# A change to a kernel

A Trainium2 kernel in raw Bass. Each change is traced through the code before it is run; then its result is given, and at the end why.

## The inputs

From the reference program:

~~~python
kernel_name = 'mk_seq_postln_d2_jaxref_r4_8a5948'
~~~

The reference program's inputs, by name, type and shape:

~~~text
L0_attn_x: float32 [4, 1024, 256]
L0_attn_Wq: float32 [256, 256]
L0_attn_Wk: float32 [256, 256]
L0_attn_Wv: float32 [256, 512]
L0_attn_Wg: float32 [256, 512]
L0_attn_Wgk1: float32 [256, 16]
L0_attn_Wgk2: float32 [16, 256]
L0_attn_bgk2: float32 [256]
L0_attn_Wo: float32 [512, 256]
L0_attn_rms_w: float32 [128]
L0_ffn_ln_gamma: float32 [256]
L0_ffn_ln_beta: float32 [256]
L0_ffn_router_w: float32 [8, 256]
L0_ffn_gate_up_w: float32 [8, 1536, 256]
L0_ffn_down_w: float32 [8, 256, 768]
L0_ffn_shared_gate_up_w: float32 [512, 256]
L0_ffn_shared_down_w: float32 [256, 256]
L1_attn_Wq: float32 [512, 256]
L1_attn_bq: float32 [512]
L1_attn_Wk: float32 [512, 256]
L1_attn_bk: float32 [512]
L1_attn_Wv: float32 [256, 256]
L1_attn_bv: float32 [256]
L1_attn_Wo: float32 [256, 256]
L1_attn_bo: float32 [256]
L1_attn_head_norm_w: float32 [16, 16]
L1_attn_lq1: float32 [16, 16]
L1_attn_lk1: float32 [16, 16]
L1_attn_lq2: float32 [16, 16]
L1_attn_lk2: float32 [16, 16]
L1_ffn_Wr: float32 [256, 8]
L1_ffn_Wi: float32 [8, 256, 256]
L1_ffn_Wo: float32 [8, 256, 256]
~~~

## The kernel

This version passes the check below. Parts that the changes do not touch are left out, as marked.

~~~python
from collections import namedtuple
from contextlib import ExitStack
import numpy as np
import concourse.bass as bass
from concourse import mybir
F32 = mybir.dt.float32
BF16 = mybir.dt.bfloat16
F32R = mybir.dt.float32r
I32 = mybir.dt.int32
U32 = mybir.dt.uint32
NT = 71
ALU = mybir.AluOpType
ACT = mybir.ActivationFunctionType
AX = mybir.AxisListType.X
HALF = (0, 1)
# ... lines 16 to 27 left out
def leave(e, K, before):
    before.done(e)
    e.sem_inc(K.left, 1)
def clear(e, K, bank, stage):
    e.wait_ge(K.left, 5 * stage)
# ... lines 33 to 40 left out
def layernorm_stats(e, step, ST, MV, tiles):
    for i, t in enumerate(tiles):
# ... lines 43 to 52 left out
def layernorm_apply(e, K, tiles, outs):
    return [e.tensor_scalar(o, t, K.MV[:, i, 0:1], K.RS[:, i:i + 1], ALU.subtract, ALU.mult)
            for i, (t, o) in enumerate(zip(tiles, outs))]
# ... lines 56 to 58 left out
def gla(nc, A, K, PS, D, own):
    ctx = ExitStack()
    S = GLA(K.banks[0])
# ... lines 62 to 87 left out
    ST8 = sb("S", [128, 2, 2, 4, 128])
# ... lines 89 to 153 left out
    def act(e):
        def explog():
            e.preload_act_table_set("natural_log_exp_and_others")
        for t in range(9):
            u = t - 1
            bank = turned[t]
            if t == 0:
                e.wait_ge(S.g_xt0, 16)
                e.activation(XTH[:], XTS[0][:], ACT.Copy).then_inc(S.xhi, 1)
                e.wait_ge(S.g_ld_w, 64)
                for n in "qkvg":
                    e.activation(WH[n][0][:], raw[n], ACT.Copy).then_inc(S.whi, 1)
            if t < 8:
# ... lines 167 to 171 left out
                e.activation(XG[0:16, :], PS[0:16, bank[0], :], ACT.Copy).then_inc(S.xg, 1)
                explog()
                for p in HALF:
                    kb, c = bank[5 + p], slice(512 * p, 512 * p + 512)
# ... lines 176 to 185 left out
                for b in QUAD:
# ... lines 187 to 189 left out
                    e.activation(V[:, b, :], PS[:, bank[(7, 0, 5, 6)[b]], :], ACT.Copy).then_inc(S.vv, 1)
            if t > 0:
                for b in QUAD:
# ... lines 193 to 197 left out
                    e.activation(YT[:, 4 * b:4 * b + 4, :], PS[:, bank[(7, 0, 5, 6)[b]], :].rearrange("p (h s) -> p h s", h=4), ACT.Copy).then_inc(S.yt, 1)
            if t < 8:
# ... lines 200 to 209 left out
                for p in HALF:
                    for c in HALF:
                        r = slice(64 * c, 64 * c + 64)
# ... lines 213 to 217 left out
                        a = e.activation(KZ[r, c, 2 * p:2 * p + 2, :], PS[r, bank[(7, 0)[p]], :].rearrange("p (b s) -> p b s", b=2), ACT.Copy)
# ... lines 219 to 223 left out
            if t < 8:
# ... lines 225 to 230 left out
                if t < 7:
                    e.wait_ge(xt_ld[(t + 1) % 2], nth(t + 1))
                    e.wait_ge(S.pe_g, 4 * t + 4)
                    e.activation(XTH[:], XTS[(t + 1) % 2][:], ACT.Copy).then_inc(S.xhi, 1)
# ... lines 235 to 248 left out
    def dve(e):
        ln_free = [0]
        for t in range(9):
# ... lines 252 to 254 left out
            if t == 0:
                e.wait_ge(S.xhi, 1)
                e.tensor_tensor(XTL[:], XTS[0][:], XTH[:].bitcast(F32), ALU.subtract).then_inc(S.xlo, 1)
                for i, n in enumerate("qkvg"):
                    e.wait_ge(S.whi, i + 1)
                    e.tensor_tensor(WH[n][1][:], raw[n], WH[n][0][:].bitcast(F32), ALU.subtract).then_inc(S.wlo, 1)
            if t < 8:
                for p in HALF:
                    c = slice(512 * p, 512 * p + 512)
# ... lines 264 to 268 left out
                for h in HALF:
                    for hh in HALF:
                        r = slice(64 * hh, 64 * hh + 64)
# ... lines 272 to 327 left out
            if t < 8:
# ... lines 329 to 342 left out
                for b in QUAD:
                    for hd in QUAD:
                        c = slice(128 * hd, 128 * hd + 128)
# ... lines 346 to 357 left out
    def pe(e):
# ... lines 359 to 361 left out
        for t in range(9):
            u = t - 1
            bank = turned[t]
            if t < 8:
                if t == 0:
                    e.wait_ge(S.g_ld_first, 80)
                elif t > 1:
# ... lines 369 to 374 left out
                for i, (n, h) in enumerate((n, h) for n in "qk" for h in HALF):
                    if t == 0:
                        e.wait_ge(S.wlo, 1 + i // 2)
                    elif i < 2:
# ... lines 379 to 381 left out
                    c = slice(128 * h, 128 * h + 128)
# ... lines 383 to 405 left out
            if t > 0:
                for b in QUAD:
# ... lines 408 to 410 left out
                    elif b == 0:
                        e.wait_ge(S.yy, 4 * u + 4)
                    elif b == 1:
                        e.wait_ge(S.ntt, 2 * u)
                    elif b == 2:
# ... lines 416 to 571 left out
MOE = group("""m_ld_cnt m_ld_shared m_ld_we m_xr0 m_xr1 m_st0 m_st1 m_one m_y0 m_y1
    pe_snt pe_sup pe_sdn pe_cnt pe_xt pe_up0 pe_up pe_ht pe_dn
    snt ssu shs sxa lgs probs chosen gap gexp pos place te row hot wgt hots pe_idx half idx xit si hh ht yo""")
def moe(nc, A, K, PS, D, own, before):
    ctx = ExitStack()
    S = MOE(K.banks[1])
# ... lines 578 to 658 left out
    def act(e):
        leave(e, K, before)
        def turned(t):
            for k in HALF:
# ... lines 663 to 665 left out
                e.activation(SNT[:, k, :], PS[:, k, :], ACT.Copy).then_inc(S.snt, 1)
        def hidden(t):
            for n, f in enumerate((1, 0)):
# ... lines 669 to 672 left out
        def weigh(k):
            e.wait_ge(S.hot, 2 * k + 1)
            e.activation(TIL[k][:, 1], TIL[k][:, 0], ACT.Copy, scale=CNT[:, 232:233]).then_inc(S.wgt, 1)
# ... lines 676 to 689 left out
        for s in range(NT + 1):
            if s > 0:
# ... lines 692 to 695 left out
                e.activation(HB[:, 768:1536], PS[:, b0:b0 + 2, :].rearrange("p k s -> p (k s)")[:, 0:768], ACT.Copy).then_inc(S.ht, 1)
# ... lines 697 to 702 left out
    def dve(e):
        leave(e, K, before)
        v = Vector(e, own.dve)
        def hidden(t):
            for n, f in enumerate((1, 0)):
# ... lines 708 to 748 left out
        for k, oh in enumerate((C.OH, C.LG)):
# ... lines 750 to 768 left out
        def index():
            e.wait_ge(S.pe_idx, 1)
            e.tensor_copy(IDH[:], PS[:, 7, 72:144]).then_inc(S.half, 1)
            e.wait_ge(S.half, 1)
            e.scalar_tensor_tensor(out=IDH[:], in0=PS[:, 7, 0:72], scalar=128.0, in1=IDH[:], op0=ALU.mult, op1=ALU.add).then_inc(S.half, 1)
            e.wait_ge(S.half, 2)
# ... lines 775 to 832 left out
    def pe(e):
# ... lines 834 to 843 left out
        def up(t):
# ... lines 845 to 847 left out
            for n, f in enumerate((1, 0)):
# ... lines 849 to 954 left out
def rope(nc, A, K, PS, D, own, before):
    ctx = ExitStack()
    S = ROPE(K.banks[0])
# ... lines 958 to 1042 left out
    def act(e):
        leave(e, K, before)
        def bring(n):
# ... lines 1046 to 1049 left out
            if what == "turn":
                c = slice(512 * g, 512 * g + 512)
                for k in HALF:
                    e.wait_ge(S.pe_rx, 2 * g + k + 1)
                    e.activation(XH[:, k, c], PS[:, 6 + k, :], ACT.Copy).then_inc(S.r_xhi, 1)
        def high(i):
# ... lines 1056 to 1058 left out
            e.activation(PP[i % NP][:, 0, :, :], TT[i % NP][:, 0:2, :], ACT.Copy).then_inc(S.r_hi, 1)
# ... lines 1060 to 1068 left out
        for i in HALF:
            e.activation(WWH[i][:], WW[i], ACT.Copy).then_inc(S.r_wwhi, 1)
# ... lines 1071 to 1078 left out
        e.activation(CS[1][:], CS[0][:], ACT.Copy, scale=CQ[:, 1:2]).then_inc(S.r_cs, 1)
        e.wait_ge(S.r_cs, 1)
        e.activation(CS[0][:], CS[0][:], ACT.Copy, scale=CQ[:, 0:1]).then_inc(S.r_cs, 1)
        e.activation(WVH[:], WV1[:], ACT.Copy).then_inc(S.r_vhi, 1)
# ... lines 1083 to 1088 left out
    def dve(e):
        leave(e, K, before)
        def bring(n):
# ... lines 1092 to 1113 left out
            if what == "turn":
                c = slice(512 * g, 512 * g + 512)
# ... lines 1116 to 1179 left out
    def pe(e):
        leave(e, K, before)
        idn = K.IDN
        def bring(n):
            what, g, _ = feed(n)
            if what == "turn":
                for k in HALF:
                    e.wait_ge(S.r_xn, g + 1)
                    if g in (1, 7):
                        e.wait_ge(S.r_xlo, 2 * g - 1 + k)
                    elif g > 1:
                        e.wait_ge(S.r_val, 2 * (g - 2) + k + 1)
                    for i in QUAD:
                        a = e.transpose(PS[:, 6 + k, 128 * i:128 * i + 128], X[:, 4 * g + i, 128 * k:128 * k + 128], idn[:])
                    a.then_inc(S.pe_rx, 1)
        for i in HALF:
            e.wait_ge(S.r_sqw, i + 1)
            e.wait_ge(S.r_ones, 1)
            for k in HALF:
                a = e.matmul(PS[:, 4 + i, :], ONES, SQW[i][:, k, :], start=k == 0, stop=k == 1)
            a.then_inc(S.pe_sqw, 1)
        for n in range(BEFORE_K):
            bring(n)
        for i in range(32):
            b, qi, c, hf = place(i)
            ts = slice(1024 * b + 512 * hf, 1024 * b + 512 * hf + 512)
            ka = 2 * (i % 3)
            e.wait_ge(S.r_wwlo, qi + 1)
            e.wait_ge(S.r_xlo, 2 * (2 * b + hf) + 2)
            if i == 2:
                e.wait_ge(S.r_mxw, 4)
            for o in HALF:
                if i > 2:
                    e.wait_ge(S.tt, 2 * (i - 2))
                f = slice(256 * c + 128 * o, 256 * c + 128 * o + 128)
                for k in HALF:
                    a = mm3(e, PS[:, ka + o, :], WWH[qi][:, k, f], WWL[qi][:, k, f], XH[:, k, ts], XO[:, k, ts], k == 0, k == 1)
                a.then_inc(S.pe_ab, 1)
            for n in ahead(i):
                bring(n)
            if i % 4 == 3:
                j = i // 4
                for h in HALF:
                    e.wait_ge(S.r_vlo, 1)
                    if j < 5:
                        e.wait_ge(S.r_xlo, 2 * (j + 1) + h + 1)
                    elif j == 5:
                        e.wait_ge(S.r_xlo, 15 + h)
                    else:
                        e.wait_ge(S.r_val, 2 * (j - 1) + h + 1)
                    for n in HALF:
                        t0 = 512 * j + 256 * h + 128 * n
                        for k in HALF:
                            t = slice(t0, t0 + 128)
                            a = mm3(e, PS[:, 6 + h, 256 * n:256 * n + 256], XH[:, k, t], XO[:, k, t], WVH[:, k, :], WVL[:, k, :], k == 0, k == 1)
                    a.then_inc(S.pe_val, 1)
    def done(e):
        e.wait_ge(K.cleared, 2)
        e.wait_ge(S.r_lo, 32)
        e.wait_ge(S.r_val, 16)
        for z in range(NP):
            e.wait_ge(pp_st[z], 16 * ((32 - z + NP - 1) // NP))
        for s in vs_st:
            e.wait_ge(s, 64)
    return namedtuple("Stage", "pe dve act pool sp done")(pe, dve, act, pool, sp, done)
ATT = group("""a_ld_m a_ld_w a_ld_lq a_qk0 a_qk1 a_qk2 a_qk3 a_row0 a_row1 a_row2 a_row3 a_vp0 a_vp1
    pe_mx mx mxc pe_nm mhi mlow pe_sc ex sel pe_av ot0 ot1 pe_hd ohs rcp nlr hd oa sq1 sq2 ms rt osc1 osc2 pe_pj pj pe_op op mv4 rs4 xd
    ones_k lam1 lam2 lamx nlam hnw bo idb mr""")
LAG = 2
MAXUNIT = 2.0 ** 15
def attention(nc, A, K, PS, D, own, before, keep):
    ctx = ExitStack()
    S = ATT(K.banks[1])
    s4 = lambda n, s, d=F32: keep.enter_context(nc.sbuf_tensor(n, s, d))
    sb = lambda n, s, d=F32: ctx.enter_context(nc.sbuf_tensor(n, s, d))
    X = K.X
    NE = 4
    WO1 = s4("WO1", [128, 2, 256])
    BO, HN = s4("BO", [128, 256]), s4("HN", [128, 2])
    L1, L2, NL = s4("L1", [128, 16]), s4("L2", [128, 16]), s4("NL", [128, 16])
    NM = [s4(f"NM{i}", [128, 2, 2, 2, 8]) for i in range(2)]
    MP = [s4(f"MP{i}", [32, 2, 128], F16) for i in range(2)]
    MT = s4("MT", [32, 128])
    OT = s4("OT", [128, 1024])
    OA = [s4(f"OA{i}", [128, 8, 256]) for i in range(2)]
    OB = s4("OB", [128, 8, 256])
    RC = s4("RC", [128, 8, 2, 2])
    OH = [s4(f"OH{i}", [128, 8, 2, 2, 17]) for i in range(2)]
    O1, O2 = s4("O1", [128, 8, 2, 16]), s4("O2", [128, 8, 2, 16])
    MS, ML = s4("MS", [128, 128]), s4("ML", [128, 128])
    QS = [sb(f"QS{i}", [128, 2, 1024], F16) for i in range(4)]
    KS = [sb(f"KS{i}", [128, 2, 1024], F16) for i in range(4)]
    VP = [sb(f"VP{i}", [128, 8, 288]) for i in range(2)]
    E = sb("E", [128, NE, 4, 512])
    IDB, MR = sb("IDB", [128, 128], BF16), sb("MR", [128, 128], BF16)
    LQ = OB[:].rearrange("p i d -> p (i d)").rearrange("p (a d) -> p a d", d=256)
    OTT = OB[:].rearrange("p i d -> p (i d)").rearrange("p (k s) -> p k s", k=2)
    li = 0.8 - 0.6 * 1.0
    ctx.close()
    qk_ld = (S.a_qk0, S.a_qk1, S.a_qk2, S.a_qk3)
# ... lines 1280 to 1289 stand in the diff
    def tail(w):
        return (w - 9) // 8 if w >= 9 and w % 8 == 1 else None
    turns = {}
    order = []
    def turn(key, sem, value):
        n = len(order)
        turns[key] = (2 * (n % 2), order[n - 2] if n > 1 else None)
        order.append((sem, value))
    for w in range(-2, 32):
        for s in range(24):
            if w + 2 < 32 and s in unit_of:
                turn(("max", w + 2, s), S.mx, NU * (w + 2) + unit_of[s] + 1)
            if w >= 1 and s == 4 and w + 1 < 32:
                turn(("rows", w + 1), S.mhi, 2 * w + 4)
            if w >= 1 and s == 6:
                turn(("heads", w - 1), S.ohs, w)
            if tail(w) is not None:
                b = tail(w)
                if s == 9:
                    for k in HALF:
                        turn(("join", b, k), S.pj, 2 * b + k + 1)
                if s in (12, 17):
                    q = s // 17
                    turn(("out", b, q), S.op, 2 * b + q + 1)
        if w < 0:
            turn(("rows", w + 2), S.mhi, 2 * w + 6)
    turn(("heads", 31), S.ohs, 32)
    for k in HALF:
        turn(("join", 3, k), S.pj, 7 + k)
    for q in HALF:
        turn(("out", 3, q), S.op, 7 + q)
    pairs_free = order[-2:]
    pv = lambda k: PS[:, k:k + 2, :]
    flat2 = lambda k: pv(k).rearrange("p k s -> p (k s)")
    singles = (4, 5, 6)
    def span(m):
        p, kt = blocks[m % 12]
        q0 = max(128 * kt, 512 * p)
        return p, kt, q0, 512 * p + 512 - q0
    def sp(e):
        before.done(e)
        e.dma_start(E[:, 0, 0, 0:128], A["c_mrc"]).then_inc(S.a_ld_m, 16)
        def fetch(v):
            b, g = v // 8, v % 8
            if v > 3:
                e.wait_ge(S.pe_av, 12 * (v - 3))
            for x in HALF:
                for qi, d, both, high in ((0, QS[v % 4], 0, 32), (1, KS[v % 4], 16, 0)):
                    src = D.PARTS[qi, b, x, :, 16 * g:16 * g + 16, :].rearrange("f (d y) s -> f d (y s)", y=2)
                    for r0, n in ((both, 4), (high, 2)):
                        r = 64 * x + r0
                        e.dma_start(d[r:r + 8 * n, :, :], src[0:n]).then_inc(qk_ld[v % 4], 16)
        def put_rows(v):
            e.wait_ge(S.mlow, v + 1)
            for x in HALF:
                for p in HALF:
                    r = 64 * x + 48 + p
                    e.dma_start(QS[v % 4][r:r + 1, :, :], MP[v % 2][16 * x:16 * x + 16, p, :]).then_inc(row_ld[v % 4], 16)
        def values(b):
            if b > 1:
                e.wait_ge(S.pe_av, 96 * (b - 1))
            e.dma_start(VP[b % 2][:], D.VP[b]).then_inc(vp_ld[b % 2], 16)
        fetch(0)
        for d, n in ((WO1, "wo1"), (BO, "bo"), (HN, "hn")):
# ... lines 1354 to 1370 left out
    def pool(e):
# ... lines 1372 to 1409 left out
        for w in range(32):
            for s in range(24):
                m = 12 * w + s // 2
                p, kt, q0, n = span(m)
                if w >= 1 and s == 5 and w + 1 < 32:
                    low_rows(w + 1)
                if s % 2 and q0 == 128 * kt:
                    e.wait_ge(S.ex, 4 * m + 4)
                    e.affine_select(out=E[:, m % NE, :, 0:128], in_=E[:, m % NE, :, 0:128], pattern=[[0, 4], [1, 128]],
                                    compare_op=ALU.is_ge, fill=0.0, base=0, channel_multiplier=-1).then_inc(S.sel, 1)
                if w >= 1 and s == 12:
                    add_heads(w - 1)
                if w >= 8 and w % 8 == 0:
                    if 13 <= s < 21:
                        square(w // 8 - 1, s - 13)
                if tail(w) is not None and s < 4:
                    scale(tail(w), 2 * s)
                    scale(tail(w), 2 * s + 1)
        add_heads(31)
        for i in (0, 2, 4, 6):
            square(3, i)
        for i in (0, 2, 4, 6):
            scale(3, i)
    def roots(e, b):
        e.wait_ge(S.ms, b + 1)
        rsqrt(e, own.act, K, MS[:], MS[:], ML[:], 1.0 / 16, 1).then_inc(S.rt, 1)
    def join_out(e, b):
        for k in HALF:
            kb, _ = turns["join", b, k]
            e.wait_ge(S.pe_pj, 2 * b + k + 1)
            e.wait_ge(S.ms, b + 1)
            e.activation(OTT[:, k, :], flat2(kb), ACT.Copy).then_inc(S.pj, 1)
    def root4(e, b, q):
        e.wait_ge(S.mv4, 2 * b + q + 1)
        rsqrt(e, own.act, K, K.RS[:, 0:4], K.MV[:, 0:4, 1], K.LV[:, 0:4], 1.0, 0).then_inc(S.rs4, 1)
    def act(e):
        before.done(e)
        e.preload_act_table_set("natural_log_exp_and_others")
        e.activation(IDB[:], K.IDN[:], ACT.Copy).then_inc(S.idb, 1)
        e.wait_ge(S.a_ld_m, 16)
        e.activation(MR[:], E[:, 0, 0, 0:128], ACT.Copy).then_inc(S.mr, 1)
        def lambdas():
            for i, (d, s) in enumerate(((L1, S.lam1), (L2, S.lam2))):
                e.wait_ge(s, (1, 2)[i])
                e.activation(d[:], d[:], ACT.Exp).then_inc(S.lamx, 1)
        def put_rows(v):
            kb, _ = turns["rows", v]
            e.wait_ge(S.pe_nm, v + 1)
            if v > 1:
                e.wait_ge(row_ld[v % 4 - 2], 64 * ((v - 2) // 4 + 1))
            e.activation(MP[v % 2][:, 0, :], PS[0:32, kb, 0:128], ACT.Copy, scale=-1.0 / MAXUNIT).then_inc(S.mhi, 1)
            if v > 0:
                e.wait_ge(S.mlow, v)
            e.activation(MT[:], PS[0:32, kb, 0:128], ACT.Copy, scale=-1.0 / MAXUNIT).then_inc(S.mhi, 1)
        for w in range(-2, 32):
            for s in range(24):
                if w >= 0:
                    m = 12 * w + s // 2
                    p, kt, q0, n = span(m)
                    for x in HALF:
                        i = 48 * w + 2 * s + x
                        e.wait_ge(S.pe_sc, i + 1)
                        if m >= NE:
                            e.wait_ge(S.pe_av, m - NE + 1)
# ... lines 1474 to 1486 stand in the diff
                    put_rows(w + 1)
                if w >= 8 and w % 8 == 0 and s == 23:
                    roots(e, w // 8 - 1)
                if tail(w) is not None:
                    b = tail(w)
                    if s == 9:
                        join_out(e, b)
                    if s in (14, 19):
                        root4(e, b, s // 19)
            if w < 0:
# ... lines 1497 to 1509 stand in the diff
        if v > 1:
            e.wait_ge(S.hd, v - 1)
        e.activation(OH[v % 2][:].rearrange("p i h m d -> p (i h m) d"), flat2(kb).rearrange("p (j d) -> p j d", d=32)[:, :, 0:17], ACT.Copy).then_inc(S.ohs, 1)
    def denominators(e, v):
        e.wait_ge(S.ohs, v + 1)
        if v > 0:
            e.wait_ge(S.hd, v)
        e.reciprocal(RC[:], OH[v % 2][:, :, :, :, 16]).then_inc(S.rcp, 1)
    def means(e, b):
        e.wait_ge(S.sq1, 8 * b + (8 if b < 3 else 4))
        if b == 3:
            e.wait_ge(S.sq2, 4)
        e.tensor_reduce(MS[:], OB[:].rearrange("p i (h d) -> p (i h) d", d=16), AX, ALU.add).then_inc(S.ms, 1)
    def out_add(e, b, q):
        kb, _ = turns["out", b, q]
        t0 = 8 * b + 4 * q
        e.wait_ge(S.pe_op, 2 * b + q + 1)
        e.wait_ge(S.bo, b + 1)
        e.tensor_tensor(X[:, t0:t0 + 4, :], X[:, t0:t0 + 4, :], pv(kb).rearrange("p k (i d) -> p (k i) d", i=2), ALU.add).then_inc(S.op, 1)
        e.wait_ge(S.op, 2 * b + q + 1)
        layernorm_stats(e, own.dve, K.ST, K.MV, [X[:, t0 + i, :] for i in range(4)]).then_inc(S.mv4, 1)
    def norm_x(e, b, q):
        xs = [X[:, 8 * b + 4 * q + i, :] for i in range(4)]
        e.wait_ge(S.rs4, 2 * b + q + 1)
        layernorm_apply(e, K, xs, xs)[-1].then_inc(S.xd, 1)
    def dve(e):
        before.done(e)
        def differences():
            e.wait_ge(S.a_ld_lq, 16)
            n = own.dve.on(e.tensor_tensor(LQ[:, 0, :], LQ[:, 0, :], LQ[:, 1, :], ALU.mult))
            e.tensor_tensor(LQ[:, 2, :], LQ[:, 2, :], LQ[:, 3, :], ALU.mult).then_inc(S.lam2, 1)
            e.wait_ge(own.dve.sem, n)
            e.tensor_reduce(L1[:], LQ[:, 0, :].rearrange("p (h d) -> p h d", d=16), AX, ALU.add).then_inc(S.lam1, 1)
            e.wait_ge(S.lam2, 1)
            e.tensor_reduce(L2[:], LQ[:, 2, :].rearrange("p (h d) -> p h d", d=16), AX, ALU.add).then_inc(S.lam2, 1)
        def factors():
            e.wait_ge(S.lamx, 2)
            n = own.dve.on(e.scalar_tensor_tensor(out=NL[:], in0=L2[:], scalar=-li, in1=L1[:], op0=ALU.add, op1=ALU.subtract))
            e.wait_ge(own.dve.sem, n)
            e.wait_ge(S.a_ld_w, 48)
            for k in HALF:
                e.tensor_scalar(WO1[:, k, :], WO1[:, k, :], HN[:, k:k + 1], 1.0 - li, ALU.mult, ALU.mult).then_inc(S.hnw, 1)
        def maximum(v, s):
            u = unit_of[s]
            parts = units[u]
            i, y, c0, n = parts[0]
            kb, _ = turns["max", v, s]
            nm = NM[v % 2][:, int(i > 3 and c0 == 0)]
            e.wait_ge(S.pe_mx, NU * v + u + 1)
            if v > 1 and u == 0:
                e.wait_ge(S.pe_nm, v - 1)
            both = nm.rearrange("p x y i -> p (x y) i")
            if len(parts) == 1:
                src, dst = pv(kb)[:, :, 0:n], nm[:, :, y, i]
            elif len(parts) == 2:
                src, dst = flat2(kb).rearrange("p (j s) -> p j s", j=4), both[:, :, i]
            else:
                src, dst = flat2(kb).rearrange("p (j t s) -> p j t s", j=4, t=2), both[:, :, 0:8:4]
            e.tensor_reduce(dst, src, AX, ALU.max).then_inc(S.mx, 1)
        def combine(v):
            nm = NM[v % 2][:].rearrange("p c x y i -> p c (x y) i")
            e.wait_ge(S.mx, NU * v + NU)
            e.tensor_tensor(nm[:, 0, :, 4:8], nm[:, 0, :, 4:8], nm[:, 1, :, 4:8], ALU.max).then_inc(S.mxc, 1)
        for w in range(-2, 32):
            for s in range(24):
                if w + 2 < 32 and s in unit_of:
                    maximum(w + 2, s)
                    if unit_of[s] == NU - 1:
                        combine(w + 2)
                if w >= 1 and s == 11:
                    denominators(e, w - 1)
                if w >= 8 and w % 8 == 0 and s == 21:
                    means(e, w // 8 - 1)
                if tail(w) is not None:
                    b = tail(w)
                    if s in (12, 17):
                        out_add(e, b, s // 17)
                    if s in (16, 21):
                        norm_x(e, b, s // 21)
            if w == -2:
                differences()
            if w == -1:
                factors()
        denominators(e, 31)
# ... lines 1594 to 1601 stand in the diff
    def pe_join(e, b):
        for k in HALF:
            kb, free = turns["join", b, k]
            e.wait_ge(*free)
            e.wait_ge(S.osc1, 8 * b + (8 if b < 3 else 4))
            if b == 3:
                e.wait_ge(S.osc2, 4)
            for i in range(8):
                a = e.transpose(PS[:, kb + i // 4, 128 * (i % 4):128 * (i % 4) + 128], OA[b % 2][:, i, 128 * k:128 * k + 128], K.IDN[:])
            a.then_inc(S.pe_pj, 1)
    def pe_out(e, b, q):
        kb, free = turns["out", b, q]
        e.wait_ge(*free)
        e.wait_ge(S.pj, 2 * b + 2)
        e.wait_ge(S.hnw, 2)
        for i in QUAD:
            t = 4 * q + i
            o = PS[:, kb + i // 2, 256 * (i % 2):256 * (i % 2) + 256]
            for k in HALF:
                a = e.matmul(o, OTT[:, k, 128 * t:128 * t + 128], WO1[:, k, :], start=k == 0, stop=k == 1)
        a.then_inc(S.pe_op, 1)
    def pe(e):
        before.done(e)
        def products(m, half):
# ... lines 1626 to 1637 stand in the diff
                    e.wait_ge(S.ex, 4 * m + 4)
                e.wait_ge(vp_ld[b % 2], 16 * (b // 2 + 1))
            elif n <= 256:
                return
            c0, c1 = (256 * half, min(n, 256 * half + 256))
            for jj in QUAD:
                hd = 2 * g + jj // 2
                a = e.matmul(PS[32 * jj:32 * jj + 32, 7, 512 - n + c0:512 - n + c1], VP[b % 2][:, kt, 17 * hd:17 * hd + 32],
                             E[:, m % NE, jj, c0:c1], start=kt == 0 and half == 0, stop=True, skip_group_check=True)
            if c1 == n:
                a.then_inc(S.pe_av, 1)
        def maximum(v, s):
            parts = units[unit_of[s]]
            kb, free = turns["max", v, s]
            q, k = QS[v % 4], KS[v % 4]
            if free:
                e.wait_ge(*free)
            e.wait_ge(qk_ld[v % 4], 128 * (v // 4 + 1))
            i, y, c0, n = parts[0]
            masked = c0 + n == 128 * (i + 1)
            if masked:
                if v == 0 and unit_of[s] < 9:
                    e.wait_ge(S.idb, 1)
                    e.wait_ge(S.mr, 1)
                for x in HALF:
                    e.matmul(PS[:, kb + x, 0:n * len(parts)].rearrange("p (z s) -> p z s", s=n)[:, :, n - 128:n], IDB[:],
                             MR[:].unsqueeze(1).to_broadcast([128, len(parts), 128]), start=True, stop=False, skip_group_check=True)
            for z, (i, y, c0, n) in enumerate(parts):
                for x in HALF:
                    r = slice(64 * x, 64 * x + 48)
                    a = e.matmul(PS[:, kb + x, n * z:n * z + n], q[r, y, 128 * i:128 * i + 128], k[r, y, c0:c0 + n],
                                 start=not masked, stop=True, skip_group_check=True)
            a.then_inc(S.pe_mx, 1)
        def put_rows(v):
            kb, free = turns["rows", v]
            e.wait_ge(*free)
            e.wait_ge(S.mxc, v + 1)
            e.transpose(PS[0:32, kb, 0:128], NM[v % 2][:, 0].rearrange("p x y i -> p (x y i)"), K.IDN[:]).then_inc(S.pe_nm, 1)
        for w in range(-2, 32):
            for s in range(24):
                if w + 2 < 32 and s in unit_of:
                    maximum(w + 2, s)
                if w >= 0:
                    m = 12 * w + s // 2
                    p, kt, q0, n = span(m)
                    y = s % 2
                    for x in HALF:
                        i = 48 * w + 2 * s + x
                        r = slice(64 * x, 64 * x + 50)
                        if i > 2:
                            e.wait_ge(S.ex, i - 2)
                        e.wait_ge(row_ld[w % 4], 64 * (w // 4 + 1))
                        if i == 0:
                            e.wait_ge(S.ones_k, 128)
                        e.matmul(PS[:, singles[i % 3], 0:n], KS[w % 4][r, y, 128 * kt:128 * kt + 128], QS[w % 4][r, y, q0:q0 + n],
                                 start=True, stop=True).then_inc(S.pe_sc, 1)
                if w >= 0 and m >= LAG:
                    products(m - LAG, s % 2)
                if w >= 1 and s == 4 and w + 1 < 32:
                    put_rows(w + 1)
                if w >= 1 and s == 6:
                    pe_heads(e, w - 1)
                if tail(w) is not None:
                    b = tail(w)
                    if s == 9:
                        pe_join(e, b)
                    if s in (12, 17):
                        pe_out(e, b, s // 17)
            if w < 0:
                put_rows(w + 2)
        for m in range(384 - LAG, 384):
            products(m, 0)
            products(m, 1)
        pe_heads(e, 31)
    stage = namedtuple("Stage", "pe dve act pool sp")(pe, dve, act, pool, sp)
    parts = dict(S=S, OA=OA, OB=OB, MS=MS, turns=turns, pairs_free=pairs_free, roots=roots, join_out=join_out, root4=root4, means=means, out_add=out_add,
                 norm_x=norm_x, pe_heads=pe_heads, pe_join=pe_join, pe_out=pe_out)
    return stage, namedtuple("Parts", parts)(**parts)
MIX = group("""x_ld_w x_ld_r x_st0 x_st1 pe_tx tx zhi zlo pe_jn chi clo pe_lg2 lgs2 probs2 wts1 wts2 comb pe_y yadd mv5 rs5 yn""")
def mix(nc, A, K, PS, D, own, out, at, keep):
    S = MIX(K.banks[2])
    T = at.S
    X, OA, OB = K.X, at.OA, at.OB
    sb = lambda n, s, d=F32: keep.enter_context(nc.sbuf_tensor(n, s, d))
    RW2 = sb("RW2", [128, 2, 8])
    COMB = sb("COMB", [128, 32, 8])
    WI, WO2 = sb("WI", [128, 8, 2, 256]), sb("WO2", [128, 8, 2, 256])
    CH, CL = sb("CH", [128, 2, 8, 256], F32R), sb("CL", [128, 2, 8, 256], F32R)
    XF = [OA[0][:, 4 * i:4 * i + 4, :].rearrange("p i d -> p (i d)").rearrange("p (k s) -> p k s", k=2) for i in range(2)]
    ZH, ZL = sb("ZH", [128, 2, 4096], F32R), sb("ZL", [128, 2, 4096], F32R)
    YO = [OB[:, 4 * i:4 * i + 4, :] for i in range(2)]
    C = choice(sb, "b")
    LOGITS = 7
    pl = PS[:, LOGITS, 0:256].rearrange("p (t e) -> p t e", e=8)
    y_st = (S.x_st0, S.x_st1)
    nth = lambda t: 16 * (t // 2 + 1)
    uses = {}
    kinds = []
    for n in range(6):
        kinds += [("x", n, 0), ("x", n, 1), ("join", n, 0)]
    kinds += [("join", 6, 0), ("join", 7, 0), ("x", 6, 0), ("x", 6, 1), ("x", 7, 0), ("x", 7, 1)]
    for i, (what, n, k) in enumerate(kinds):
        freed = (S.tx, 2 * n + k + 1) if what == "x" else (S.clo, n + 1)
        uses[what, n, k] = (4 + i % 3, i)
        kinds[i] = freed
    last_free = kinds[-3:]
    def free_of(key):
        bank, i = uses[key]
        return kinds[i - 3] if i > 2 else (T.ex, 32 * 48 - 2 + i)
    def sp(e):
        e.wait_ge(T.pe_av, 384)
        e.dma_start(RW2[:], A["wr2"]).then_inc(S.x_ld_r, 16)
        for x in range(8):
            e.dma_start(WI[:, x], A["wi"][x]).then_inc(S.x_ld_w, 16)
            e.dma_start(WO2[:, x], A["wo2"][x]).then_inc(S.x_ld_w, 16)
        for n in range(8):
            e.wait_ge(S.yn, n + 1)
            e.dma_start(out[:, 4 * n:4 * n + 4, :], YO[n % 2]).then_inc(y_st[n % 2], 16)
        e.wait_ge(S.x_st0, 64)
        e.wait_ge(S.x_st1, 64)
    def act(e):
        def turned(n, k):
            bank, _ = uses["x", n, k]
            xf = XF[n % 2]
            c = slice(512 * n, 512 * n + 512)
            e.wait_ge(S.pe_tx, 2 * n + k + 1)
            if k == 0:
                if n > 1:
                    e.wait_ge(S.pe_lg2, n - 1)
                    e.wait_ge(S.zlo, n - 1)
                else:
                    e.wait_ge(T.pe_pj, 6)
            e.activation(xf[:, k, :], PS[:, bank, :], ACT.Copy).then_inc(S.tx, 1)
            if k == 1:
                e.wait_ge(S.tx, 2 * n + 2)
                e.activation(ZH[:, :, c], xf, ACT.Copy).then_inc(S.zhi, 1)
        def join(x):
            bank, _ = uses["join", x, 0]
            e.wait_ge(S.pe_jn, x + 1)
            e.activation(CH[:, :, x, :], PS[:, bank, :].rearrange("p (m o) -> p m o", m=2), ACT.Copy).then_inc(S.chi, 1)
# ... lines 1778 to 1796 left out
    def dve(e):
        v = Vector(e, own.dve)
        def turned(n):
            c = slice(512 * n, 512 * n + 512)
# ... lines 1801 to 1806 left out
        def square(i):
            e.wait_ge(T.oa, 32)
            e.wait_ge(T.pe_op, 6)
            e.tensor_tensor(OB[:, i, :], OA[1][:, i, :], OA[1][:, i, :], ALU.mult).then_inc(T.sq2, 1)
        def scale(i):
            oh = OA[1][:].rearrange("p i (h d) -> p (i h) d", d=16)
            e.wait_ge(T.rt, 4)
            e.tensor_tensor(oh[:, 16 * i:16 * i + 16, :], oh[:, 16 * i:16 * i + 16, :],
                            at.MS[:, 16 * i:16 * i + 16].unsqueeze(2).to_broadcast([128, 16, 16]), ALU.mult).then_inc(T.osc2, 1)
# ... lines 1816 to 1821 left out
                if n == 2:
                    at.means(e, 3)
            if n in (4, 5):
                scale(4 * n - 15)
                scale(4 * n - 13)
        join(6)
        join(7)
        at.out_add(e, 3, 0)
        at.norm_x(e, 3, 0)
        at.out_add(e, 3, 1)
        at.norm_x(e, 3, 1)
        turned(6)
        turned(7)
        e.wait_ge(S.pe_lg2, 8)
        v.red(C.M1[:], pl, ALU.max)
        v.wait()
        e.tensor_tensor(C.LG[:], pl, UP8(C.M1[:]), ALU.subtract).then_inc(S.lgs2, 1)
        e.wait_ge(S.probs2, 1)
        choose_after(v, K, C)
        v.tt(C.OH[:], C.OH[:], UP8(C.M1[:]), ALU.mult)
        v.tt(C.LG[:], C.LG[:], UP8(C.M2[:]), ALU.mult)
        v.tt(COMB[:], C.OH[:], C.LG[:], ALU.add)
        v.wait()
        for n in range(8):
            for i in QUAD:
                t = 4 * n + i
                for ep in QUAD:
                    g = 16 * n + 4 * i + ep
                    e.wait_ge(S.pe_y, g + 1)
                    for j in HALF:
                        if 2 * ep + j:
                            v.wait()
                        a = e.scalar_tensor_tensor(out=X[:, t, :], in0=PS[:, g % 7, 256 * j:256 * j + 256], scalar=COMB[:, t, 2 * ep + j:2 * ep + j + 1],
                                                   in1=X[:, t, :], op0=ALU.mult, op1=ALU.add)
                        if j == 0:
                            v.put(a)
                    a.then_inc(S.yadd, 1)
                    e.wait_ge(S.yadd, g + 1)
            xs = [X[:, 4 * n + i, :] for i in range(4)]
            layernorm_stats(e, own.dve, K.ST, K.MV, xs).then_inc(S.mv5, 1)
            e.wait_ge(S.rs5, n + 1)
            if n > 1:
                e.wait_ge(y_st[n % 2], nth(n - 2))
            else:
                e.wait_ge(T.pe_op, 8)
            layernorm_apply(e, K, xs, [YO[n % 2][:, i, :] for i in range(4)])[-1].then_inc(S.yn, 1)
    def pe(e):
        idn = K.IDN
        def turned(n, k):
            bank, _ = uses["x", n, k]
            e.wait_ge(*free_of(("x", n, k)))
            e.wait_ge(T.xd, n + 1)
            for i in QUAD:
                a = e.transpose(PS[:, bank, 128 * i:128 * i + 128], X[:, 4 * n + i, 128 * k:128 * k + 128], idn[:])
            a.then_inc(S.pe_tx, 1)
        def join(x):
            bank, _ = uses["join", x, 0]
            e.wait_ge(*free_of(("join", x, 0)))
            e.wait_ge(S.x_ld_w, 256)
            for m in HALF:
                for k in HALF:
                    a = e.matmul(PS[:, bank, 256 * m:256 * m + 256], WI[:, x, k, 128 * m:128 * m + 128], WO2[:, x, k, :], start=k == 0, stop=k == 1)
            a.then_inc(S.pe_jn, 1)
# ... lines 1885 to 1891 stand in the diff
                    a = e.matmul(pl[:, 4 * n + i, :], XF[n % 2][:, k, 128 * i:128 * i + 128], RW2[:, k, :], start=k == 0, stop=k == 1)
            a.then_inc(S.pe_lg2, 1)
        for n in range(6):
            turned(n, 0)
            turned(n, 1)
            join(n)
            logits(n)
        join(6)
        join(7)
        at.pe_join(e, 3)
        at.pe_out(e, 3, 0)
        at.pe_out(e, 3, 1)
        for n in (6, 7):
            turned(n, 0)
            turned(n, 1)
        for n in (6, 7):
            logits(n)
        for n in range(8):
            for i in QUAD:
                ts = slice(128 * (4 * n + i), 128 * (4 * n + i) + 128)
                for ep in QUAD:
                    g = 16 * n + 4 * i + ep
                    if g == 0:
                        for s, val in (*at.pairs_free, *last_free):
                            e.wait_ge(s, val)
                    if g >= 7:
                        e.wait_ge(S.yadd, g - 6)
                    e.wait_ge(S.zlo, n + 1)
                    e.wait_ge(S.clo, 2 * ep + 2)
                    for k in HALF:
                        a = mm3(e, PS[:, g % 7, :].rearrange("p (e o) -> p e o", e=2), ZH[:, k, ts], ZL[:, k, ts],
                                CH[:, k, 2 * ep:2 * ep + 2, :], CL[:, k, 2 * ep:2 * ep + 2, :], k == 0, k == 1)
                    a.then_inc(S.pe_y, 1)
    return namedtuple("Stage", "pe dve act pool sp")(pe, dve, act, lambda e: None, sp)
def program(nc, A, out):
    with ExitStack() as ctx:
        PS = ctx.enter_context(nc.psum_tensor("PS", [128, 8, 512], F32))
        sb = lambda n, s, d=F32, c=ctx: c.enter_context(nc.sbuf_tensor(n, s, d))
        small = dict(IDN=sb("IDN", [128, 128]), EPS=sb("EPS", [128, 4]), ST=sb("ST", [128, 4, 6]), MV=sb("MV", [128, 4, 2]),
                     LV=sb("LV", [128, 4]), RS=sb("RS", [128, 4]), IREV=sb("IREV", [128, 8]), SCL=sb("SCL", [128, 1]),
                     GT=[sb(f"GT{i}", [128, 32]) for i in range(2)], PI=[sb(f"PI{i}", [128, 32], U32) for i in range(2)])
        first = ExitStack()
        small.update(NALL=sb("NALL", [128, 32, 256], F32, first), LGA=sb("LGA", [128, 32, 8], F32, first), X=None,
                     banks=[[ctx.enter_context(nc.semaphore(f"s{i}_{j}")) for j in range(n)] for i, n in enumerate((57, 53, 22))],
                     left=ctx.enter_context(nc.semaphore("left")), cleared=ctx.enter_context(nc.semaphore("cleared")),
                     gathered=[ctx.enter_context(nc.semaphore(f"gathered{i}")) for i in range(3)], fetched=[ctx.enter_context(nc.semaphore(f"fetched{i}")) for i in range(2 * AHEAD + 2)])
        K = namedtuple("Kept", small)(**small)
        dram = lambda n, s, d=F32: nc.dram_tensor(n, s, d, kind="Internal").ap()
        D = dict(XN=dram("x_normed", (4096, 256)), YS=dram("ys_sorted", (128 * NT, 256)), XR=dram("x_resid", (128, 32, 256)),
                 PARTS=dram("parts", (2, 4, 2, 4, 128, 1024), F16), VP=dram("values", (4, 128, 8, 288)))
        D = namedtuple("Dram", D)(**D)
        own = {n: Step(ctx.enter_context(nc.semaphore(f"own_{n}"))) for n in ("dve", "act", "pool")}
        own = namedtuple("Own", own)(**own)
        st_gla = gla(nc, A, K, PS, D, own)
        st_moe = moe(nc, A, K, PS, D, own, st_gla)
        first.close()
        K = K._replace(X=sb("X", [128, 32, 256]))
        st_rope = rope(nc, A, K, PS, D, own, st_moe)
        late = ExitStack()
        st_att, parts = attention(nc, A, K, PS, D, own, st_rope, late)
        st_mix = mix(nc, A, K, PS, D, own, out, parts, late)
        stages = (st_gla, st_moe, st_rope, st_att, st_mix)
        with nc.Block() as block:
# ... lines 1955 to 1975 left out
def layout(inputs):
# ... lines 1977 to 1997 left out
    tk = lambda w: kc(np.ascontiguousarray(w.T))
    a["rw"] = tk(f("L0_ffn_router_w"))
    a["we"] = np.stack([np.concatenate([tk(g).reshape(128, -1), tk(d).reshape(128, -1)], 1)
                        for g, d in zip(f("L0_ffn_gate_up_w"), f("L0_ffn_down_w"))])
# ... lines 2002 to 2007 left out
    for n in "qk":
        W, v = f("L1_attn_W" + n), f("L1_attn_b" + n)
        w.append(tk(W[order]))
        bb.append(v[order].reshape(4, 128).T)
# ... lines 2012 to 2023 left out
    a["hn"] = np.ascontiguousarray(f("L1_attn_head_norm_w").reshape(2, 128).T)
# ... lines 2025 to 2040 left out
~~~

## The check

Each version is built for the chip and then run in the instruction-level simulator with its race detector on. The run must end, and the outputs must be finite and agree with the reference within bounds. A version can fail by a data race, a semaphore race, a deadlock, NaN or inf, wrong values, a read of memory that it has not written, or a refusal by the build. The simulator fills memory that was never written with NaN and refuses most reads of bytes that still belong to an earlier tile.

## Change 1, to the kernel above

~~~diff
--- before.py
+++ after.py
@@ -1280,10 +1280,12 @@
     row_ld = (S.a_row0, S.a_row1, S.a_row2, S.a_row3)
     vp_ld = (S.a_vp0, S.a_vp1)
     last = lambda i, y: (i, y, 128 * (i // 4 * 4), 128 * (i % 4 + 1))
-    units = [[(i, y, 0, 512)] for i in range(4, 8) for y in HALF]
-    units += [[last(i, y)] for i in (2, 3, 6, 7) for y in HALF]
-    units += [[last(i, y) for y in HALF] for i in (1, 5)] + [[last(i, y) for y in HALF for i in (0, 4)]]
-    slots = [2 * n + s for n in range(12) for s in HALF if 2 * n + s not in (3, 7, 11, 15, 21)]
+    left = [[(i, y, 0, 512)] for i in range(4, 8) for y in HALF]
+    right = [[last(i, y)] for i in (3, 7) for y in HALF]
+    shorter = [[last(i, y)] for i in (2, 6) for y in HALF]
+    short = [[last(i, y) for y in HALF] for i in (1, 5)] + [[last(i, y) for y in HALF for i in (0, 4)]]
+    units = left[0:2] + shorter[0:2] + short[0:1] + left[2:8] + right + shorter[2:4] + short[1:3]
+    slots = [s for s in range(24) if s not in (3, 5, 7, 21, 23)]
     unit_of = dict(zip(slots, range(19)))
     NU = len(units)
     blocks = [(p, kt) for p in HALF for kt in range(4 * p + 4)]
@@ -1474,13 +1476,10 @@
                         elif i == 0:
                             e.wait_ge(S.mr, 1)
                         e.activation(E[:, m % NE, 2 * (s % 2) + x, 0:n], PS[:, singles[i % 3], 0:n], ACT.Exp, scale=K.SCL[:]).then_inc(S.ex, 1)
-                    if s == 11:
-                        e.wait_ge(S.pe_av, 12 * w + 4)
-                        if w > 0:
-                            e.wait_ge(S.pe_hd, w)
-                        e.activation(OT[:, 0:512], PS[:, 7, :], ACT.Copy).then_inc(S.ot0, 1)
-                if w >= 1 and s == 3:
-                    second_half(e, w - 1)
+                    if s in (9, 11):
+                        out_of(e, w, 0, s == 11)
+                if w >= 1 and s in (1, 3):
+                    out_of(e, w - 1, 1, s == 3)
                 if w >= 1 and s == 7:
                     take_heads(e, w - 1)
                 if w >= 1 and s == 4 and w + 1 < 32:
@@ -1497,13 +1496,15 @@
                 put_rows(w + 2)
             if w == -2:
                 lambdas()
-        second_half(e, 31)
+        out_of(e, 31, 1, False)
+        out_of(e, 31, 1, True)
         take_heads(e, 31)
-    def second_half(e, w):
-        e.wait_ge(S.pe_av, 12 * w + 12)
+    def out_of(e, w, p, rest):
+        e.wait_ge(S.pe_av, 12 * w + 8 * p + 3 + rest)
         if w > 0:
             e.wait_ge(S.pe_hd, w)
-        e.activation(OT[:, 512:1024], PS[:, 7, :], ACT.Copy).then_inc(S.ot1, 1)
+        c = slice(384, 512) if rest else slice(0, 384)
+        e.activation(OT[:, 512 * p + c.start:512 * p + c.stop], PS[:, 7, c], ACT.Copy).then_inc((S.ot0, S.ot1)[p], 1)
     def take_heads(e, v):
         kb, _ = turns["heads", v]
         e.wait_ge(S.pe_hd, v + 1)
@@ -1594,8 +1595,8 @@
     def pe_heads(e, v):
         kb, free = turns["heads", v]
         e.wait_ge(*free)
-        e.wait_ge(S.ot0, v + 1)
-        e.wait_ge(S.ot1, v + 1)
+        e.wait_ge(S.ot0, 2 * v + 2)
+        e.wait_ge(S.ot1, 2 * v + 2)
         for i in range(8):
             a = e.transpose(PS[:, kb + i // 4, 128 * (i % 4):128 * (i % 4) + 128], OT[:, 128 * i:128 * i + 128], K.IDN[:])
         a.then_inc(S.pe_hd, 1)
@@ -1626,12 +1627,12 @@
             w = m // 12
             b, g = w // 8, w % 8
             p, kt, q0, n = span(m)
+            if kt == 0:
+                if p == 1:
+                    e.wait_ge(S.ot0, 2 * w + 1 + half)
+                elif w > 0:
+                    e.wait_ge(S.ot1, 2 * w - 1 + half)
             if half == 0:
-                if kt == 0:
-                    if p == 1:
-                        e.wait_ge(S.ot0, w + 1)
-                    elif w > 0:
-                        e.wait_ge(S.ot1, w)
                 if q0 == 128 * kt:
                     e.wait_ge(S.sel, 8 * w + kt + 1)
                 else:
@@ -1885,7 +1886,7 @@
         def logits(n):
             e.wait_ge(S.tx, 2 * n + 2)
             if n == 0:
-                e.wait_ge(T.ot1, 32)
+                e.wait_ge(T.ot1, 64)
                 e.wait_ge(S.x_ld_r, 16)
             for i in QUAD:
                 for k in HALF:
~~~

### Trace

1. Hunks.
- H1: `units` reordered, `slots` now skips 3, 5, 7, 21, 23; touches `unit_of`, `NU`, `turns` (bank pairs 0/1, 2/3), `NM`, `S.mx`, `S.pe_mx`, `S.idb`, `S.mr`.
- H2: ACT calls `out_of(e, w, 0, ..)` at s = 9, 11 and `out_of(e, w-1, 1, ..)` at s = 1, 3.
- H3: `second_half` becomes `out_of`: PSUM bank 7 to `OT` in columns 0:384 and 384:512, wait `pe_av >= 12w+8p+3+rest`, two increments of `ot0`/`ot1` per w.
- H4: `pe_heads` waits `ot0`, `ot1` >= 2v+2.
- H5: `products` with kt == 0 waits `ot0 >= 2w+1+half` (p = 1) or `ot1 >= 2w-1+half` (p = 0).
- H6: mix `logits(0)` waits `ot1 >= 64`.

2. Blocks. `blocks` holds (0,0..3) at m%12 = 0..3 and (1,0..7) at 4..11. n = 512, 384, 256, 128 for p = 0; for p = 1, 512 up to kt = 4, then 384, 256, 128. `products` writes `PS[32*jj:32*jj+32, 7, 512-n+c0:512-n+c1]` for jj = 0..3, so all four quadrants of bank 7. `pe_av` rises once per block, when `c1 == n`, so `pe_av >= j` means blocks 0..j-1 are complete. PE issues `products(m - 2, s % 2)` at step s, with m = 12w + s//2.

3. Values of the new waits. p = 0, rest False: `pe_av >= 12w+3`, blocks kt = 0..2 done. p = 0, rest True: 12w+4, the old value. p = 1, rest False: 12w+11, kt = 0..6 done. p = 1, rest True: 12w+12, the old value. Are columns 0:384 final at the early wait? The remaining block has n = 128 and writes columns 384:512 only, so the copied columns hold their final sums.

4. Is bank 7 free of TensorE during the early copy? Take w = 0, p = 0. ACT at s = 9 runs the exps i = 18, 19, waits `pe_av >= 3`, then reads `PS[:, 7, 0:384]` on all 128 partitions. PE at s = 8 runs `products(2, 0)` (n = 256, `pe_av` = 3); at s = 9 `products(2, 1)` returns. At s = 10 PE issues the scores i = 20 (wait `ex >= 18`) and i = 21 (wait `ex >= 19`), then `products(3, 0)`, which writes `PS[.., 7, 384:512]`.
Waits ahead of that matmul: kt = 3, so the new `if kt == 0` block is skipped. q0 = 384 = 128·kt, so `sel >= 4`; that `affine_select` waited `ex >= 16`. `vp_ld` is a DMA. `maximum(2, 10)` waits on its turn: s = 9 and s = 8 both hold max turns, so `free` is an `S.mx` value from DVE. `ex >= 19` is the exp i = 18, which precedes the copy on the ACT queue. No wait of PE depends on the copy's `ot0` increment.

5. The reverse order: does the copy wait for `products(3, 0)`? It waits 3, and that block raises `pe_av` to 4. For w > 0, `pe_hd >= w` comes from `pe_heads` at s = 6, earlier still. So the ACT read of bank 7, columns 0:384, and the PE write of bank 7, columns 384:512, on the same quadrants have no order in either direction. The Trainium skill, page "PSUM — Partial Sum Buffer", states that two engines on one bank × quadrant collide even at disjoint columns, that colliding readers can get wrong data, and that the guard must go by bank, not address. Before the change the single copy waited `12w+4` and the next write waited `ot0 >= w+1`, which kept the bank exclusive. This is a bank conflict at w = 0, s = 9/10.

6. Same test for p = 1, w = 1. ACT at s = 1 waits `pe_av >= 11` and reads 0:384. PE ran `products(10, 0)` at s = 0 (`pe_av` = 11) and at s = 2 runs `products(11, 0)` into 384:512 after `ex >= 48+5-2 = 51` (exp i = 50, before the copy) and `sel >= 8`. Unordered again. Middle trip w = 16, s = 9: wait 195, the write is block 195, the same gap. Last trip: `out_of(e, 31, 1, False)` waits 383, while PE's tail runs `products(383, 0)` with no `ot1` wait.

7. A second overlap, from H5. w = 0, s = 12: `products(4, 0)` (p = 1, kt = 0) waits `ot0 >= 1` only, and writes columns 0:256 with `start=True`. The rest copy at ACT s = 11 reads 384:512 and gives `ot0` = 2. PE's last wait on ACT before it is `ex >= 25-2 = 23`, the exp i = 22, which precedes that copy. Bytes are disjoint, the bank is shared, nothing orders them. Half 1 (256:512) waits `ot0 >= 2`, so by bytes it is ordered. For p = 0, w = 1: half 0 waits `ot1 >= 1`, half 1 `ot1 >= 2`, the same pattern. The written-bits are unharmed: `start` clears bits, not data, and half 1 overwrites where they are clear.

8. Counts. `ot0` and `ot1` each reach 2 per w: 64 at the end, meeting H6. `pe_heads(v)` at (v+1, s = 6) needs `ot0 >= 2v+2` (ACT, v, s = 11) and `ot1 >= 2v+2` (ACT, v+1, s = 3): both earlier. `OT` rewrite: `pe_hd >= w` covers the transposes of w-1 for both pieces. Columns 0:384, 384:512, 512:896, 896:1024 cover `OT`.

9. Deadlock? ACT (w, 9) needs PE (w, 8); (w, 11) needs PE (w, 10); (w+1, 1) needs PE (w+1, 0); (w+1, 3) needs PE (w+1, 2). PE (w, 12/13) needs ACT (w, 9/11); PE (w, 4/5) needs ACT (w, 1/3). Every wait points to an earlier or equal step with the producer first. `turns` is rebuilt from `unit_of` in the order PE follows.

10. H1. Units: 2+2+1+6+4+2+2 = 19; slots 24−5 = 19. The set is the old one, and the last unit still triggers `combine`, now at s = 22. `NM` destinations depend on i, y, c0 only. `left` units: `c0+n = 512` against 128(i+1) >= 640, unmasked. The first masked unit for v = 0 is now index 2, and `unit_of[s] < 9` makes it wait `idb` and `mr`; later masked units follow those waits on the PE queue. `pe_nm >= v-1` stays on u = 0.

11. `e.wait_ge(*free)` needs a non-None turn: rows, heads, join and out turns all come after the first two. `3 + rest` is an integer sum. The copies are fp32 PSUM to fp32 SBUF on ScalarE, legal.

12. Weighing. Build, counts, progress and byte-level order hold. The fault lies in bank 7: ScalarE reads it while TensorE may write other columns of it, first at w = 0 between ACT s = 9 and PE s = 10, and several times in each w after. No printed line orders the pair on any schedule. The Trainium skill does not say at what granularity the detector tracks PSUM, but a bank conflict likely counts as a data race. The version is expected to fail by a data race on PSUM bank 7.

Verdict before the run: it fails with a data race (chance of passing: 14 in 100).

### Result

The version failed with a data race.

~~~text
PsumBankConflict: PSUM bank conflict (core 0): PE WRITE(PS) and the earlier Activation READ(PS) both use PSUM bank 7, partitions 0-31, and nothing orders them: the earlier instruction is Activation instruction #686 and engine PE is only synchronized with Activation instructions through #684.
Prior Instruction I-4821 : ACT Activation wait:S[s1_22]>=3 out=[dt.float32@OT_set:[[1024, 128], [1, 384]]] in=[dt.float32@PS_set+3584:[[4096, 128], [1, 384]], 0, 1, 0] func=ActivationFunctionType.Copy  update:S[s1_23]++1
Current Instruction I-27972 :  PE Matmult wait:S[s1_11]>=16 out=[dt.float32@PS_set+3968:[[4096, 32], [1, 128]]] in=[dt.float32@E_set+6144:[[8192, 128], [1, 128]], dt.float32@VP0_set+864:[[2304, 128], [1, 32]]] start_tensor_calc=False stop_tensor_calc=True tile_size=(128, 32) tile_position=(0, 0) 
~~~

## Trying a fix

Steps 4 and 5 found it: Activation #686 waits `pe_av` >= 3 and reads from +3584, 384 wide; the matmul writes 128 from +3968, block 3's columns. Its printed wait, 16, is `vp_ld`. Step 6's p = 1 pair and step 7's restarts share the missing ordering and are mended too.

~~~diff
--- before.py
+++ after.py
@@ -1628,10 +1628,12 @@
             b, g = w // 8, w % 8
             p, kt, q0, n = span(m)
-            if kt == 0:
-                if p == 1:
-                    e.wait_ge(S.ot0, 2 * w + 1 + half)
-                elif w > 0:
-                    e.wait_ge(S.ot1, 2 * w - 1 + half)
             if half == 0:
+                if kt == 4 * p + 3:
+                    e.wait_ge((S.ot0, S.ot1)[p], 2 * w + 1)
+                elif kt == 0:
+                    if p == 1:
+                        e.wait_ge(S.ot0, 2 * w + 2)
+                    elif w > 0:
+                        e.wait_ge(S.ot1, 2 * w)
                 if q0 == 128 * kt:
                     e.wait_ge(S.sel, 8 * w + kt + 1)
~~~

Each last block now follows the 384-column copy, and each restart of bank 7 follows the 128-column copy. The new waits need ACT at s = 9 or 1, which need PE at s = 8 or 0, so no circle appears; the tail needs `ot1` >= 63 after block 382. Both copies stay split and the units keep their new order. A fault elsewhere in the reordered units remains the main risk, and a small one. Chance of passing: 90 in 100.

The patched version passed the check.

The pass confirms that the added order closes the reported conflict and brings no deadlock in the simulator; the patched version was not run on a chip. It cures the fault. The forecast's "The new waits need ACT at s = 9 or 1" fits the last blocks; the raised restart waits need s = 11 or 3. Given up are the early half-0 restart and the copy's overlap with the last block. No run tested the restart waits alone.

## Why change 1 failed

The rule comes from the Trainium skill, page "PSUM — Partial Sum Buffer": two engines may not use one bank × quadrant unordered, even at disjoint columns.

Before the change, one copy took the whole bank after the group's last block, and the next group's first matmul waited `S.ot0 >= w + 1` or `S.ot1 >= w`.

On a chip (not run), an overlap in time raises `PSUM_COLLISION` and the read can return wrong data.

The trace in hindsight. Steps 4 and 5 decided it, and they hold. The message settles the doubt of step 12: the detector reports PSUM by bank and partitions ("bank 7, partitions 0-31"), and disjoint columns did not exempt the pair. The overlaps of steps 6 and 7 recount correctly but were never reported, since the check stopped at the first; the patched version orders both. Step 9's progress argument, and the fix's "so no circle appears", did not cover `low_rows` and `add_heads`, whose lines are left out; the patched version's pass shows no deadlock there.

To carry over. When a PSUM evacuation is split by columns or moved earlier, check that every matmul still to write that bank × quadrant is ordered against each piece of the copy by a semaphore; final data in disjoint columns is not enough.
